# A change to a kernel

A Trainium2 kernel in Tile for eight cores. Each change is traced through the code before it is run; then its result is given, and at the end why.

## The inputs

From the reference program:

~~~python
kernel_name = 'mk_recurrent_d1_jaxref_r2_96d178'
~~~

The reference program's inputs, by name, type and shape, before any split over the cores:

~~~text
L0_attn_x: bfloat16 [8, 1024, 512]
L0_attn_local_qkv_w: bfloat16 [512, 384]
L0_attn_sparse_qkv_w: bfloat16 [512, 384]
L0_attn_memory_bank: bfloat16 [64, 128]
L0_attn_memory_proj_w: bfloat16 [512, 128]
L0_attn_mem_out_w: bfloat16 [256, 128]
L0_attn_mem_out_b: bfloat16 [128]
L0_attn_pred_in_w: bfloat16 [512, 128]
L0_attn_pred_in_b: bfloat16 [128]
L0_attn_pred1_w: bfloat16 [128, 256]
L0_attn_pred1_b: bfloat16 [256]
L0_attn_pred2_w: bfloat16 [256, 128]
L0_attn_pred2_b: bfloat16 [128]
L0_attn_warboss_w: bfloat16 [512, 512]
L0_attn_warboss_b: bfloat16 [512]
L0_ffn_w1: bfloat16 [512, 2048]
L0_ffn_b1: bfloat16 [2048]
L0_ffn_w2: bfloat16 [2048, 512]
L0_ffn_b2: bfloat16 [512]
~~~

## The kernel

This version passes the check below.

~~~python
import concourse.tile as tile
from concourse import libnrt, mybir
from concourse.masks import make_identity
BF = mybir.dt.bfloat16
F32 = mybir.dt.float32
I32 = mybir.dt.int32
ALU = mybir.AluOpType
ACTF = mybir.ActivationFunctionType
AX = mybir.AxisListType
T = 1024
D = 512
H = 128
NT = T // 128
SCALE = float(H) ** -0.5
KTOP = 102
NCNT = 5
NA = 5
def input_shard_spec():
    return {"L0_attn_x": (("core_a", "core_b", "hbm"), None, None)}
def kernel(tc, ins, outs):
    nc = tc.nc
    out = outs[0]
    I = {k[3:]: v for k, v in ins.items()}
    x = I["attn_x"]
    import contextlib
    es = contextlib.ExitStack()
    with es:
        cst = es.enter_context(tc.tile_pool(name="cst", bufs=1))
        wk = es.enter_context(tc.tile_pool(name="wk", bufs=2))
        ps = es.enter_context(tc.psum_pool(name="ps", bufs=2))
        dr = es.enter_context(tc.tile_pool(name="dr", bufs=1, space=_dram()))
        def ct(shape, dt=BF, name=None):
            return cst.tile(shape, dt, name=name, tag=name)
        xt = [ct([128, D], BF, f"x{i}") for i in range(NT)]
        for i in range(NT):
            (nc.sync if i % 2 == 0 else nc.scalar).dma_start(out=xt[i][:], in_=x[0, i * 128:(i + 1) * 128, :])
        def load(shape, name, src, eng=nc.sync):
            t = ct(shape, BF, name)
            eng.dma_start(out=t[:], in_=src)
            return t
        def chunks(w):
            return w.rearrange("(c p) n -> p c n", p=128)
        wqkv_s = load([128, 4, 384], "wqkvs", chunks(I["attn_sparse_qkv_w"]))
        wpi = load([128, 4, 128], "wpi", chunks(I["attn_pred_in_w"]))
        bsm = ct([128, 5], BF, "bsm")
        for j, k in enumerate(["attn_pred_in_b", "attn_mem_out_b", "attn_pred2_b"]):
            nc.sync.dma_start(out=bsm[:, j:j + 1], in_=I[k].rearrange("(p c) -> p c", c=1))
        nc.sync.dma_start(out=bsm[:, 3:5], in_=I["attn_pred1_b"].rearrange("(c p) -> p c", p=128))
        wp1 = load([128, 256], "wp1", I["attn_pred1_w"][:, :])
        wqkv_l = load([128, 4, 384], "wqkvl", chunks(I["attn_local_qkv_w"]))
        b1 = load([128, 16], "b1", I["ffn_b1"].rearrange("(c p) -> p c", p=128))
        w1 = [load([128, 4, 512], f"w1_{j}", chunks(I["ffn_w1"][:, j * 512:(j + 1) * 512])) for j in range(4)]
        wmem = load([128, 4, 128], "wmem", chunks(I["attn_memory_proj_w"]))
        mb = load([64, 128], "mb", I["attn_memory_bank"][:, :])
        mo = load([128, 2, 128], "mo", chunks(I["attn_mem_out_w"]))
        wp2 = load([128, 2, 128], "wp2", chunks(I["attn_pred2_w"]))
        w2 = [load([128, 4, 512], f"w2_{j}", chunks(I["ffn_w2"][j * 512:(j + 1) * 512, :])) for j in range(4)]
        wb = load([128, 4, 512], "wb", chunks(I["attn_warboss_w"]))
        b2r = load([128, 512], "b2r", I["ffn_b2"][:].partition_broadcast(128))
        wbr = load([1, 512], "wbr", I["attn_warboss_b"].rearrange("(p n) -> p n", p=1))
        ident = ct([128, 128], BF, "ident")
        make_identity(nc, ident[:])
        ones1 = ct([128, 1], BF, "ones1")
        nc.gpsimd.memset(ones1[:], 1.0)
        onesr = ct([1, 128], BF, "onesr")
        nc.gpsimd.memset(onesr[:], 1.0)
        halfc = ct([128, 8], F32, "halfc")
        nc.gpsimd.memset(halfc[:], 0.5)
        nhalf = ct([128, 8], F32, "nhalf")
        nc.gpsimd.memset(nhalf[:], -0.5)
        mone = ct([128, 8], F32, "mone")
        nc.gpsimd.memset(mone[:], -1.0)
        iota8 = ct([128, 8], F32, "iota8")
        for j in range(8):
            nc.gpsimd.memset(iota8[:, j:j + 1], float(j))
        xnT = ct([128, 4, T], BF, "xnT")
        def layernorm(i):
            st = wk.tile([128, 6], F32, name="st")
            mv = wk.tile([128, 2], F32, name="mv")
            nc.vector.bn_stats(out=st[:], in_=xt[i][:])
            nc.vector.bn_aggr(out=mv[:], in_=st[:])
            rs = wk.tile([128, 2], F32, name="rs")
            nc.gpsimd.tensor_scalar(rs[:, 1:2], mv[:, 1:2], 1e-5, None, ALU.add)
            nc.gpsimd.tensor_tensor(out=rs[:, 0:1], in0=rs[:, 1:2], in1=nhalf[:, 0:1], op=ALU.pow)
            xn = wk.tile([128, D], BF, name="xn")
            nc.vector.tensor_scalar(xn[:], xt[i][:], mv[:, 0:1], rs[:, 0:1], ALU.subtract, ALU.mult)
            tp = ps.tile([128, NT, 128], BF, name="at", tag="at")
            for c in range(4):
                nc.tensor.transpose(tp[:, c, :], xn[:, c * 128:(c + 1) * 128], ident[:])
            nc.scalar.copy(out=xnT[:, :, i * 128:(i + 1) * 128], in_=tp[:, 0:4, :])
        def proj_half(dst, w_ap, n, evac):
            p = ps.tile([128, 512], F32, name="mm", tag="mm")
            for c in range(4):
                nc.tensor.matmul(p[:], w_ap(c), xnT[:, c, n * 512:(n + 1) * 512], start=c == 0, stop=c == 3)
            evac(dst[:, n * 512:(n + 1) * 512], p[:])
        qs, ks = ct([128, T], BF, "qs"), ct([128, T], BF, "ks")
        ql, kl = ct([128, T], BF, "ql"), ct([128, T], BF, "kl")
        h1 = ct([128, T], BF, "h1")
        h2 = ct([128, 2, T], BF, "h2")
        xp = ct([128, T], BF, "xp")
        kn = ct([128, NT, 132], BF, "kn")
        combT = ct([128, 4, T], BF, "combT")
        nc.gpsimd.memset(kn[:, :, 128:129], 1.0)
        def vscale(o, i):
            nc.vector.tensor_scalar(o, i, SCALE, None, ALU.mult)
        def vcopy(o, i):
            nc.vector.tensor_copy(out=o, in_=i)
        for n in range(2):
            for i in range(n * 4, n * 4 + 4):
                layernorm(i)
            proj_half(ks, lambda c: wqkv_s[:, c, 128:256], n, lambda o, i: nc.scalar.copy(out=o, in_=i))
            proj_half(qs, lambda c: wqkv_s[:, c, 0:128], n, vscale)
            tp = ps.tile([128, NT, 128], BF, name="at", tag="at")
            for j in range(4):
                nc.tensor.transpose(tp[:, j, :], ks[:, (n * 4 + j) * 128:(n * 4 + j + 1) * 128], ident[:])
            nc.scalar.copy(out=kn[:, n * 4:n * 4 + 4, 0:128], in_=tp[:, 0:4, :])
        pc = ps.tile([128, 512], F32, name="mm", tag="mm")
        for i in range(NT):
            nc.tensor.matmul(pc[:, 0:129], kn[:, i, 0:128], kn[:, i, 0:129], start=i == 0, stop=i == NT - 1)
        C = ct([128, 132], BF, "C")
        nc.vector.tensor_scalar(C[:, 0:129], pc[:, 0:129], 1.0 / T, None, ALU.mult)
        cq = ct([128, T], BF, "cq")
        for n in range(2):
            p = ps.tile([128, 512], F32, name="mm", tag="mm")
            sl = slice(n * 512, (n + 1) * 512)
            nc.tensor.matmul(p[:], C[:, 0:128], qs[:, sl], start=True, stop=True)
            nc.vector.tensor_tensor(out=cq[:, sl], in0=p[:], in1=qs[:, sl], op=ALU.mult)
        pm = ps.tile([128, 512], F32, name="mm", tag="mm")
        for i in range(NT):
            sl = slice(i * 128, (i + 1) * 128)
            nc.tensor.matmul(pm[:, i:i + 1], cq[:, sl], ones1[:], start=True, stop=True)
            nc.tensor.matmul(pm[:, 8 + i:9 + i], qs[:, sl], C[:, 128:129], start=True, stop=True)
        mom = ct([128, 16], F32, "mom")
        nc.vector.tensor_copy(out=mom[:], in_=pm[:, 0:16])
        sd = ct([128, 8], F32, "sd")
        t0 = ct([128, 8], F32, "t0")
        nc.gpsimd.tensor_tensor(out=sd[:], in0=mom[:, 8:16], in1=mom[:, 8:16], op=ALU.mult)
        nc.gpsimd.tensor_tensor(out=sd[:], in0=mom[:, 0:8], in1=sd[:], op=ALU.subtract)
        nc.gpsimd.tensor_scalar(sd[:], sd[:], 1e-12, None, ALU.max)
        nc.gpsimd.tensor_tensor(out=sd[:], in0=sd[:], in1=halfc[:], op=ALU.pow)
        nc.gpsimd.tensor_scalar(t0[:], sd[:], 1.2816, None, ALU.mult)
        nc.gpsimd.tensor_tensor(out=t0[:], in0=t0[:], in1=mom[:, 8:16], op=ALU.add)
        negm = ct([128, NT], F32, "negm")
        Pt = [ct([128, T], F32, f"P{i}") for i in range(NT)]
        kth, pick, fix = (ct([128, NT], F32, n) for n in ("kth", "pick", "fix"))
        nc.gpsimd.memset(fix[:], 0.0)
        fb = ct([128, T], F32, "fb")
        fb8 = ct([128, 8], F32, "fb8")
        den = ct([128, 2 * NT], F32, "den")
        def scores(q, k, i):
            s = ps.tile([128, T], F32, name="S", tag="S")
            for n in range(2):
                nc.tensor.matmul(s[:, n * 512:(n + 1) * 512], q[:, i * 128:(i + 1) * 128], k[:, n * 512:(n + 1) * 512], start=True, stop=True)
            return s
        junk_a = ct([128, T], BF, "junk_a")
        gp = nc.gpsimd
        class Search:
            def __init__(self, i0, G):
                self.i0, self.G = i0, G
                self.s = {}
                self.cols = slice(i0, i0 + G)
                self.X = ct([128, 3, G], F32, f"X{i0}")
                self.B = ct([128, 2, 2, G], F32, f"B{i0}")
                self.M = ct([128, 3, 1, G], F32, f"M{i0}")
                self.W = ct([128, 2, 2, G], F32, f"W{i0}")
                self.V = ct([128, 4, G], F32, f"V{i0}")
                self.best = ct([128, 2, G], F32, f"best{i0}")
                self.tau = ct([128, G], F32, f"tau{i0}")
                self.g9 = ct([128, G], F32, f"g9{i0}")
                self.idx = ct([128, G], I32, f"idx{i0}")
                self.ridx = ct([128, G], F32, f"ridx{i0}")
                self.fidx = ct([128, G], F32, f"fidx{i0}")
                self.miss = ct([128, G], BF, f"miss{i0}")
                self.count = ct([1, 1], I32, f"count{i0}")
                self.flags = ct([1, 128 * G], BF, f"flags{i0}")
            def scores(self, j):
                i = self.i0 + j
                self.s[j] = scores(qs, ks, i)
                nc.vector.tensor_reduce(out=negm[:, i:i + 1], in_=self.s[j][:], axis=AX.X, op=ALU.max, negate=True)
            def weights(self, j):
                i = self.i0 + j
                nc.scalar.activation(out=Pt[i][:], in_=self.s[j][:], func=ACTF.Exp, bias=negm[:, i:i + 1], scale=1.0)
            def init(self):
                gp.tensor_scalar(self.g9[:], sd[:, self.cols], 9.0 / 360.0, None, ALU.mult)
                gp.tensor_tensor(out=self.X[:, 0, :], in0=t0[:, self.cols], in1=negm[:, self.cols], op=ALU.add)
            def step(self, it, between={}):
                G, X, B, M, W, V = self.G, self.X, self.B, self.M, self.W, self.V
                nc.scalar.activation(out=X[:, 2, :], in_=X[:, 0, :], func=ACTF.Exp)
                for j in range(G):
                    nc.scalar.activation(out=junk_a[:], in_=Pt[self.i0 + j][:], func=ACTF.Sign, scale=-1.0,
                                         bias=X[:, 2, j:j + 1], accum_out=X[:, 1, j:j + 1])
                    for f in between.get(j, ()):
                        f()
                if it == 0:
                    gp.tensor_scalar(V[:, 0, :], X[:, 1, :], -829.0, None, ALU.add)
                    gp.tensor_tensor(out=V[:, 0, :], in0=V[:, 0, :], in1=self.g9[:], op=ALU.mult)
                    for side in range(2):
                        gp.tensor_tensor(out=B[:, side, 0, :], in0=X[:, 0, :], in1=V[:, 0, :], op=ALU.subtract)
                        gp.tensor_scalar(B[:, side, 1, :], X[:, 1, :], -8.0, 9 * 829.0, ALU.mult, ALU.add)
                gp.tensor_scalar(M[:, 1, 0, :], X[:, 1, :], 829.0, None, ALU.is_lt)
                gp.tensor_scalar(M[:, 0:3:2, 0, :], X[:, 1:2, :].to_broadcast([128, 2, G]), 829.0, None, ALU.is_ge)
                gp.tensor_tensor(out=W[:], in0=X[:, 0:2, :].unsqueeze(1).to_broadcast([128, 2, 2, G]), in1=M[:, 1:3, :, :].to_broadcast([128, 2, 2, G]), op=ALU.mult)
                gp.tensor_tensor(out=B[:], in0=B[:], in1=M[:, 0:2, :, :].to_broadcast([128, 2, 2, G]), op=ALU.mult)
                gp.tensor_tensor(out=B[:], in0=B[:], in1=W[:], op=ALU.add)
                if it < NCNT - 1:
                    gp.tensor_tensor(out=W[:, 0, :, :], in0=B[:, 1, :, :], in1=B[:, 0, :, :], op=ALU.subtract)
                    gp.tensor_scalar(V[:, 0, :], W[:, 0, 1, :], 1.0, None, ALU.max)
                    gp.tensor_tensor(out=V[:, 0, :], in0=V[:, 0, :], in1=mone[:, 0:G], op=ALU.pow)
                    gp.tensor_scalar(V[:, 1, :], B[:, 0, 1, :], -1.0, 829.0, ALU.mult, ALU.add)
                    gp.tensor_tensor(out=V[:, 1, :], in0=V[:, 1, :], in1=W[:, 0, 0, :], op=ALU.mult)
                    gp.tensor_tensor(out=V[:, 3, :], in0=V[:, 1, :], in1=V[:, 0, :], op=ALU.mult)
                    gp.tensor_tensor(out=X[:, 0, :], in0=B[:, 0, 0, :], in1=V[:, 3, :], op=ALU.add)
                    return
                gp.tensor_scalar(M[:, 0, 0, :], B[:, 0, 1, :], 821.5, None, ALU.is_ge)
                gp.tensor_scalar(M[:, 1, 0, :], B[:, 0, 1, :], 821.5, None, ALU.is_lt)
                gp.tensor_tensor(out=B[:], in0=B[:], in1=M[:, 0:2, :, :].to_broadcast([128, 2, 2, G]), op=ALU.mult)
                gp.tensor_tensor(out=self.best[:], in0=B[:, 0, :, :], in1=B[:, 1, :, :], op=ALU.add)
                nc.scalar.activation(out=self.tau[:], in_=self.best[:, 0, :], func=ACTF.Exp)
                gp.tensor_scalar(self.ridx[:], self.best[:, 1, :], 0.5, -411.25, ALU.mult, ALU.add)
                gp.tensor_copy(out=self.idx[:], in_=self.ridx[:])
                gp.tensor_copy(out=self.fidx[:], in_=self.idx[:])
                gp.tensor_scalar(V[:, 0, :], self.best[:, 1, :], 821.5, None, ALU.is_lt)
                gp.tensor_scalar(V[:, 1, :], self.best[:, 1, :], 836.5, None, ALU.is_gt)
                gp.tensor_tensor(out=self.miss[:], in0=V[:, 0, :], in1=V[:, 1, :], op=ALU.add)
            def tally(self):
                nc.scalar.dma_start(out=self.flags[:].rearrange("o (p g) -> o p g", g=self.G), in_=self.miss[:])
            def rescue(self):
                G = self.G
                nc.vector.tensor_reduce(out=self.count[:], in_=self.flags[:], axis=AX.X, op=ALU.max)
                rv = nc.values_load(self.count[0:1, 0:1], engines=(mybir.EngineType.DVE,), min_val=0, max_val=128)
                with tc.If(rv > 0):
                    for j in range(G):
                        i = self.i0 + j
                        src = Pt[i]
                        for r in range((KTOP - 1) // 8):
                            nc.vector.max(out=fb8[:], in_=src[:])
                            nc.vector.match_replace(out=fb[:], in_to_replace=fb8[:], in_values=src[:], imm_value=-1.0)
                            src = fb
                        nc.vector.max(out=fb8[:], in_=src[:])
                        nc.vector.tensor_copy(out=fix[:, i:i + 1], in_=fb8[:, (KTOP - 1) % 8:(KTOP - 1) % 8 + 1])
            def finish(self, j):
                i = self.i0 + j
                mk = wk.tile([128, T], F32, name="mk", tag="mk", bufs=1)
                nc.vector.scalar_tensor_tensor(out=mk[:], in0=Pt[i][:], scalar=self.tau[:, j:j + 1], in1=Pt[i][:], op0=ALU.is_lt, op1=ALU.mult)
                m8 = wk.tile([128, 16], F32, name="m8")
                nc.vector.max(out=m8[:, 0:8], in_=mk[:])
                nc.vector.scalar_tensor_tensor(out=m8[:, 8:16], in0=iota8[:], scalar=self.fidx[:, j:j + 1], in1=m8[:, 0:8], op0=ALU.is_equal, op1=ALU.mult, accum_out=pick[:, i:i + 1])
            def settle(self, j):
                i = self.i0 + j
                nc.vector.tensor_tensor(out=kth[:, i:i + 1], in0=pick[:, i:i + 1], in1=fix[:, i:i + 1], op=ALU.max)
        v = ct([128, NT, 256], BF, "v")
        def other_projections():
            for n in range(2):
                proj_half(kl, lambda c: wqkv_l[:, c, 128:256], n, vcopy)
                proj_half(ql, lambda c: wqkv_l[:, c, 0:128], n, vscale)
        def values():
            for i in range(0, NT, 2):
                p = ps.tile([128, 512], F32, name="mm", tag="mm")
                for k in range(2):
                    for h, w in enumerate((wqkv_l, wqkv_s)):
                        for c in range(4):
                            nc.tensor.matmul(p[:, k * 256 + h * 128:k * 256 + (h + 1) * 128], xnT[:, c, (i + k) * 128:(i + k + 1) * 128],
                                             w[:, c, 256:384], start=c == 0, stop=c == 3)
                vcopy(v[:, i:i + 2, :], p[:].rearrange("p (k f) -> p k f", k=2))
        def prediction_out():
            for n in range(2):
                sl = slice(n * 512, (n + 1) * 512)
                p = ps.tile([128, 512], F32, name="mm", tag="mm")
                for c in range(2):
                    nc.tensor.matmul(p[:], wp2[:, c, :], h2[:, c, sl], start=c == 0, stop=c == 1)
                nc.vector.tensor_scalar(combT[:, 3, sl], p[:], bsm[:, 2:3], None, ALU.add)
        hT = ct([128, 16, T], BF, "hT")
        def ffn1(n, w0, w1_):
            sl = slice(n * 512, (n + 1) * 512)
            for wc in range(w0, w1_):
                p = ps.tile([128, 512], F32, name="mm", tag="mm")
                for c in range(4):
                    nc.tensor.matmul(p[:], w1[wc // 4][:, c, (wc % 4) * 128:(wc % 4 + 1) * 128], xnT[:, c, sl], start=c == 0, stop=c == 3)
                nc.vector.tensor_scalar(hT[:, wc, sl], p[:], b1[:, wc:wc + 1], 0.0, ALU.add, ALU.max)
        mbT = ct([128, 64], BF, "mbT")
        mbo = ct([64, 128], BF, "mbo")
        mse = ct([128, NT, 64], F32, "mse")
        msm = ct([128, NT], F32, "msm")
        mss = ct([128, NT], F32, "mss")
        msb = ct([128, NT, 64], BF, "msb")
        mwT = ct([64, NT, 128], BF, "mwT")
        def memory_scores():
            for n in range(2):
                proj_half(xp, lambda c: wmem[:, c, :], n, vcopy)
            tp = ps.tile([128, NT, 128], BF, name="at", tag="at")
            nc.tensor.transpose(tp[:, 0, 0:64], mb[:], ident[0:64, 0:64])
            vcopy(mbT[:], tp[:, 0, 0:64])
            p = ps.tile([128, 512], F32, name="at", tag="at")
            nc.tensor.matmul(p[0:64, 0:128], mbT[:], mo[:, 1, :], start=True, stop=True)
            vcopy(mbo[:], p[0:64, 0:128])
            p = ps.tile([128, 512], F32, name="at", tag="at")
            for i in range(NT):
                nc.tensor.matmul(p[:, i * 64:(i + 1) * 64], xp[:, i * 128:(i + 1) * 128], mbT[:], start=True, stop=True)
            pv = p[:].rearrange("p (i m) -> p i m", m=64)
            nc.vector.tensor_reduce(out=msm[:], in_=pv, axis=AX.X, op=ALU.max)
            nc.vector.tensor_tensor(out=mse[:], in0=pv, in1=msm[:].unsqueeze(2).to_broadcast([128, NT, 64]), op=ALU.subtract)
        def memory_exp():
            nc.scalar.activation(out=mse[:], in_=mse[:], func=ACTF.Exp)
        def memory_out():
            nc.vector.tensor_reduce(out=mss[:], in_=mse[:], axis=AX.X, op=ALU.add)
            nc.vector.reciprocal(out=mss[:], in_=mss[:])
            nc.vector.tensor_tensor(out=msb[:], in0=mse[:], in1=mss[:].unsqueeze(2).to_broadcast([128, NT, 64]), op=ALU.mult)
            tp = ps.tile([128, NT, 128], BF, name="at", tag="at")
            for i in range(NT):
                nc.tensor.transpose(tp[0:64, i, :], msb[:, i, :], ident[:])
            vcopy(mwT[:], tp[0:64, :, :])
            for n in range(2):
                sl = slice(n * 512, (n + 1) * 512)
                p = ps.tile([128, 512], F32, name="mm", tag="mm")
                nc.tensor.matmul(p[:], mo[:, 0, :], xp[:, sl], start=True, stop=False)
                nc.tensor.matmul(p[:], mbo[:], mwT[:, n * 4:(n + 1) * 4, :], start=False, stop=True)
                nc.vector.tensor_scalar(combT[:, 2, sl], p[:], bsm[:, 1:2], None, ALU.add)
        rden = ct([128, 2 * NT], F32, "rden")
        nml = ct([128, NT], F32, "nml")
        class Attend:
            def __init__(self, head, i):
                self.head, self.i, self.col = head, i, head * NT + i
            def scores(self):
                i = self.i
                if self.head == 0:
                    self.s = scores(ql, kl, i)
                    nc.vector.tensor_reduce(out=nml[:, i:i + 1], in_=self.s[:], axis=AX.X, op=ALU.max, negate=True)
            def weights(self):
                i, c = self.i, self.col
                pb = wk.tile([128, T], BF, name="pb")
                if self.head == 0:
                    nc.scalar.activation(out=pb[:], in_=self.s[:], func=ACTF.Exp, bias=nml[:, i:i + 1], scale=1.0, accum_out=den[:, c:c + 1])
                else:
                    nc.vector.scalar_tensor_tensor(out=pb[:], in0=Pt[i][:], scalar=kth[:, i:i + 1], in1=Pt[i][:], op0=ALU.is_ge, op1=ALU.mult,
                                                   accum_out=den[:, c:c + 1])
                nc.vector.reciprocal(out=rden[:, c:c + 1], in_=den[:, c:c + 1])
                tag = "S" if c > NT + 4 else "at"
                self.tp = ps.tile([128, NT, 128], BF, name=tag, tag=tag)
                for j in range(NT):
                    nc.tensor.transpose(self.tp[:, j, :], pb[:, j * 128:(j + 1) * 128], ident[:])
            def product(self):
                h = self.head
                pT = wk.tile([128, NT, 128], BF, name="pT")
                nc.scalar.copy(out=pT[:], in_=self.tp[:])
                self.o = ps.tile([128, 512], F32, name="at", tag="at")
                for j in range(NT):
                    nc.tensor.matmul(self.o[:, 0:128], pT[:, j, :], v[:, j, h * 128:(h + 1) * 128], start=j == 0, stop=j == NT - 1)
            def done(self):
                c, i = self.col, self.i
                on = wk.tile([128, 128], BF, name="on")
                nc.scalar.activation(out=on[:], in_=self.o[:, 0:128], func=ACTF.Copy, scale=rden[:, c:c + 1])
                tp2 = ps.tile([128, NT, 128], BF, name="at", tag="at")
                nc.tensor.transpose(tp2[:, 0, :], on[:], ident[:])
                vcopy(combT[:, self.head, i * 128:(i + 1) * 128], tp2[:, 0, :])
        class Out:
            def __init__(self, i):
                self.i = i
            def ffn2(self):
                i = self.i
                pz = ps.tile([128, 512], F32, name="mm", tag="mm")
                for wc in range(16):
                    nc.tensor.matmul(pz[:], hT[:, wc, i * 128:(i + 1) * 128], w2[wc // 4][:, wc % 4, :], start=wc == 0, stop=wc == 15)
                self.z = wk.tile([128, 512], F32, name="z")
                nc.vector.tensor_tensor(out=self.z[:], in0=pz[:], in1=b2r[:], op=ALU.add)
            def gate(self):
                th = wk.tile([128, 512], F32, name="th", bufs=1)
                nc.scalar.activation(out=th[:], in_=self.z[:], func=ACTF.Tanh, scale=0.5)
                self.gg = ct([128, 512], BF, f"gg{self.i}")
                nc.vector.scalar_tensor_tensor(out=self.gg[:], in0=th[:], scalar=1.0, in1=self.z[:], op0=ALU.add, op1=ALU.mult)
            def final(self):
                i = self.i
                tag = "mm" if i > 4 else "at"
                pso = ps.tile([128, 512], F32, name=tag, tag=tag)
                nc.tensor.matmul(pso[:], onesr[:], wbr[:], start=True, stop=False)
                for c in (2, 3, 0, 1):
                    nc.tensor.matmul(pso[:], combT[:, c, i * 128:(i + 1) * 128], wb[:, c, :], start=False, stop=c == 1)
                so = wk.tile([128, 512], F32, name="so", bufs=1) if i % 2 else cq[:].bitcast(F32)
                nc.vector.scalar_tensor_tensor(out=so[:], in0=pso[:], scalar=0.5, in1=self.gg[:], op0=ALU.mult, op1=ALU.mult)
                (nc.vector if i == NT - 1 else nc.gpsimd).tensor_tensor(out=xt[i][:], in0=so[:], in1=xt[i][:], op=ALU.add)
        L = [Attend(0, i) for i in range(NT)]
        P = [Attend(1, i) for i in range(NT)]
        O = [Out(i) for i in range(NT)]
        NB = NT - NA
        S0, S1 = Search(0, NA), Search(NA, NB)
        def finish(i):
            S = S0 if i < NA else S1
            S.finish(i - S.i0)
            if i == S.i0:
                S.rescue()
            S.settle(i - S.i0)
        def prediction_in_pe():
            for n in range(2):
                proj_half(h1, lambda c: wpi[:, c, :], n, lambda o, i: nc.vector.tensor_scalar(o, i, bsm[:, 0:1], None, ALU.add))
        def prediction_in_act():
            for n in range(2):
                sl = slice(n * 512, (n + 1) * 512)
                for c in range(2):
                    p = ps.tile([128, 512], F32, name="at", tag="at")
                    nc.tensor.matmul(p[:], wp1[:, c * 128:(c + 1) * 128], h1[:, sl], start=True, stop=True)
                    nc.scalar.activation(out=h2[:, c, sl], in_=p[:], func=ACTF.Gelu, bias=bsm[:, 3 + c:4 + c], scale=1.0)
        todo = [(n, w) for n in range(2) for w in range(16)][8:]
        def ffn1_some(count):
            for n, w in todo[:count]:
                ffn1(n, w, w + 1)
            del todo[:count]
        recv = [dr.tile([8, 128, D], BF, name=f"recv{i}", tag=f"recv{i}") for i in range(NT)]
        cc = es.enter_context(tc.collective(replica_groups=[list(range(8))], shared_outs=[r[:] for r in recv], sems=NT))
        def gather(tiles):
            for arm in tc.SwitchCoreId([mybir.EngineType.Pool, mybir.EngineType.SP]):
                rank = arm.logical % 8
                base = arm.logical - rank
                def phys(r):
                    return libnrt.logical_to_physical_core_id(base + r, arm.node_id_4)
                root = phys(0)
                if rank == 0:
                    if tiles[0] == 0:
                        cc.wait_entry_barrier(synchronizes=[r[:] for r in recv])
                    inc = sum(bin(libnrt.get_dma_mask_from_physical(phys(r), root)).count("1") for r in range(1, 8))
                    for i in tiles:
                        rows = slice(i * 128, (i + 1) * 128)
                        nc.sync.dma_start(out=out[0, rows, :], in_=xt[i][:])
                        cc.wait_inc(cc.sems[i], inc, acquire=[recv[i][:]])
                        nc.sync.dma_start(out=out[1:8, rows, :], in_=recv[i][1:8])
                else:
                    pa = libnrt.PhysicalAddress.from_phys(root, node_id=arm.node_id_4)
                    for i in tiles:
                        cc.remote_dma(recv[i][rank], xt[i][:], remote_sem=cc.sems[i], pid=pa.pnc, routing_id=pa.rid,
                                      dma_engine_mask=libnrt.get_dma_mask_from_physical(arm.pa.phys, root))
        late = 5
        with tc.manual_schedule(engines={mybir.EngineType.Activation}):
            for j in range(NA):
                S0.scores(j)
                S0.weights(j)
            S0.init()
            prediction_in_pe()
            other_projections()
            values()
            ffn1(0, 0, 8)
            for k in range(10):
                if k < NB:
                    S1.scores(k)
                if 1 <= k <= 8:
                    L[k - 1].scores()
                if k == 3:
                    memory_scores()
                if 5 <= k < 5 + late:
                    finish(k - 5)
                last = (NA if k < 5 else NB) - 1
                between = {1: []}
                if 3 <= k:
                    between[1].append(L[k - 3].done)
                if k >= 7:
                    between[1].append(P[k - 7].done)
                if k == 4:
                    between[2] = [memory_exp]
                if 5 <= k:
                    between[0] = [O[k - 5].gate]
                (S0 if k < 5 else S1).step(k % 5, between)
                if k == 0:
                    prediction_in_act()
                if 2 <= k <= 9:
                    L[k - 2].product()
                if 6 <= k:
                    P[k - 6].product()
                if k == 4:
                    S0.tally()
                if k == 9:
                    S1.tally()
                if k < NB:
                    S1.weights(k)
                if k == NB - 1:
                    S1.init()
                if 1 <= k <= 8:
                    L[k - 1].weights()
                if 5 <= k < 5 + late:
                    P[k - 5].weights()
                if k == 5:
                    memory_out()
                    prediction_out()
                if k >= 8:
                    gather([k - 8])
                if k >= 7:
                    O[k - 7].final()
                ffn1_some(6)
                if k >= 2:
                    O[k - 2].ffn2()
            L[7].done()
            P[3].done()
        O[3].final()
        gather([2, 3])
        P[4].product()
        P[4].done()
        for i in range(late, NT):
            finish(i)
            P[i].weights()
            if i == late:
                O[5].gate()
                O[4].final()
                O[6].gate()
                O[7].gate()
        for i in range(late, NT):
            P[i].product()
            P[i].done()
            O[i].final()
            gather([4, 5] if i == late else [i])
def _dram():
    import concourse.bass as bass
    return bass.MemoryType.DRAM
~~~

## The check

Each version is built for the chip and then run in the instruction-level simulator with its race detector on. The run must end, and the outputs must be finite and agree with the reference within bounds. A version can fail by a data race, a semaphore race, a deadlock, NaN or inf, wrong values, a read of memory that it has not written, or a refusal by the build. The simulator fills memory that was never written with NaN and refuses most reads of bytes that still belong to an earlier tile. Tile gives a tile its slot at its first write; tiles of one tag take their slots in the order in which the code first writes them, while other ready work may be reordered; a deadlock over slots is found when the kernel is built.

## Change 1, to the kernel above

~~~diff
--- before.py
+++ after.py
@@ -447,10 +447,10 @@
                     finish(k - 5)
                 last = (NA if k < 5 else NB) - 1
                 between = {1: []}
-                if 3 <= k:
-                    between[1].append(L[k - 3].done)
-                if k >= 7:
-                    between[1].append(P[k - 7].done)
+                if 2 <= k:
+                    between[1].append(L[k - 2].done)
+                if k >= 6:
+                    between[1].append(P[k - 6].done)
                 if k == 4:
                     between[2] = [memory_exp]
                 if 5 <= k:
@@ -458,10 +458,6 @@
                 (S0 if k < 5 else S1).step(k % 5, between)
                 if k == 0:
                     prediction_in_act()
-                if 2 <= k <= 9:
-                    L[k - 2].product()
-                if 6 <= k:
-                    P[k - 6].product()
                 if k == 4:
                     S0.tally()
                 if k == 9:
@@ -474,35 +470,35 @@
                     L[k - 1].weights()
                 if 5 <= k < 5 + late:
                     P[k - 5].weights()
+                if 1 <= k <= 8:
+                    L[k - 1].product()
+                if 5 <= k < 5 + late:
+                    P[k - 5].product()
                 if k == 5:
                     memory_out()
                     prediction_out()
-                if k >= 8:
-                    gather([k - 8])
                 if k >= 7:
-                    O[k - 7].final()
+                    gather([k - 7])
+                if k >= 6:
+                    O[k - 6].final()
                 ffn1_some(6)
                 if k >= 2:
                     O[k - 2].ffn2()
-            L[7].done()
-            P[3].done()
-        O[3].final()
-        gather([2, 3])
-        P[4].product()
-        P[4].done()
+            P[4].done()
+        O[4].final()
+        gather([3, 4])
         for i in range(late, NT):
             finish(i)
             P[i].weights()
             if i == late:
                 O[5].gate()
-                O[4].final()
                 O[6].gate()
                 O[7].gate()
         for i in range(late, NT):
             P[i].product()
             P[i].done()
             O[i].final()
-            gather([4, 5] if i == late else [i])
+            gather([i])
 def _dram():
     import concourse.bass as bass
     return bass.MemoryType.DRAM
~~~

### Trace

1. The hunks in order.
 - Hunk 1: inside `between[1]`, `L[k-2].done` and `P[k-6].done` replace `L[k-3].done` and `P[k-7].done`. This touches `on`, PSUM tag `at`, `combT`.
 - Hunk 2: the products after `step` go away (`pT`, tag `at`).
 - Hunk 3: `L[k-1].product` and `P[k-5].product` now follow the two `weights` calls.
 - Hunk 3: `gather([k-7])` starts at k=7 and `O[k-6].final()` at k=6 (tag `at`, `cc.sems`, `xt`).
 - Hunk 3: after the loop come `P[4].done`, `O[4].final`, `gather([3, 4])`, then one gather per tile. No new tile, shape or operand appears.

2. Index coverage by hand.
 - L: weights and product at k=1..8 give L0..L7; done at k=2..9 gives L0..L7.
 - P: weights and product at k=5..9 give P0..P4; done at k=6..9 gives P0..P3, and P4 follows the loop. P5..P7 stay in the tail.
 - Finals: k=6..9 gives O0..O3, then O4, then O5..O7.
 - Gathers: k=7,8,9 give 0,1,2, then [3,4], then 5,6,7. Every index occurs exactly once.

3. Does a final read `combT` or `gg` too early? `O[k-6].final` reads heads 0 and 1 at tile k-6. At k=6, P0.done ran in this trip's `step` and L0.done at k=2. At k=9, P3.done is in the same trip. `gg0` comes from `O[k-5].gate` at k=5; `gg3` from k=8; `gg4` from k=9, before O4.final. `combT[:, 2]` and `combT[:, 3]` come from `memory_out` and `prediction_out` at k=5, before the first final at k=6. All writers precede in code, and Tile derives the dependences.

4. Does a gather send `xt[i]` before its add? k=7 gathers tile 0, whose final was at k=6; k=9 gathers tile 2, final at k=8; [3,4] follows O3.final (k=9) and O4.final. The sends read the finished tile.

5. Can semaphores collide? Each tile keeps its own `cc.sems[i]` and `recv[i]`; root waits once for `inc`, and seven ranks send once each. The test `tiles[0] == 0` still puts `wait_entry_barrier` in the first gather. The number of blocks goes from 6 to 7, but no arrival counter is shared between two of them. Senders wait on nothing from rank 0 after the barrier.

6. Slots of `at`, two of one bank each (S takes 4 banks, mm 2, at 2, all 8). First trips: k=1 writes tp_L0, the ACT copy to `pT` frees it, and o_L0 is held until `on` at k=2. At k=3 o_L1 holds one slot while `memory_scores` writes three `at` tiles in turn. Each is freed by Vector reads (`mbT`, `mbo`, then `msm` and `mse`), so the other slot suffices.

7. Middle trip k=5, the suspicious one. Order of first writes: tp2_L3, tp_L4, tp_P0, o_L4, o_P0, then the tile of `memory_out`. Both slots are now held by o_L4 and o_P0, which only `on` at k=6 reads. Can ACT reach those reads without `memory_out`? At k=6 ACT runs the exp of X, a Sign, `O[1].gate`, another Sign, then on_L4. Gate 1 needs z of O1, whose ffn2 was at k=3, before any mm tile of k=5. The search needs Pool results of the earlier step only. So on_L4 frees a slot, the memory transposes take it, `mwT` is copied, and the slot returns.

8. Does that wait block mm in a circle? `memory_out` may hold mm slots until `mwT` exists, and later mm tiles (prediction, O3.ffn2) queue behind. O3's z additionally needs gate 1 at k=6. ACT work up to on_L4 needs none of these. The chain is finite. O2's z needed gate 0 at k=5, whose z dates from k=2; nothing new stands before it except L3.product and L4's ordinary scores.

9. Finals on `at`: at k=6 the order is tp2_L4, tp2_P0, tp_L5, tp_P1, o_L5, o_P1, pso0. pso0 waits until on_L5 at k=7; ACT does not wait on pso0 for that. The next tile tp2_L5 needs o_P1 freed by on_P1, the next `done` on ACT. `on` has two buffers: on_L5 needs on_L4 freed by tp2_L4, which precedes tp_L5, whose pT copy precedes on ACT. No cycle. At k=9 only P4 is produced, so pso3 finds the second slot; then tp2_P4 and pso4 follow.

10. Does P.product on ACT at k=5 wait on something later on ACT? P0.weights on Vector needs `kth`, from `finish(0)`, from `tau` and the flags DMA. `S0.tally` is issued on ACT at k=4, earlier. P4.weights at k=9 likewise needs tile 4 of S0. S1's `rescue` still follows `S1.tally` at k=9.

11. Buffers of `pb` and `pT`: two each; at k=5 they hold one L and one P tile, freed by transposes and product matmuls whose o slots come free as the ACT copies empty tp_L4 and tp_P0. The `so` alias onto `cq` for even i is ordered by tracked accesses: O2 overwrites it after Pool's add for O0.

12. PSUM banks: could Tensor writes meet ACT reads in one bank? Each `at` tile owns a whole bank and its next owner waits for release. The Trainium skill's PSUM page demands guarding by bank and quadrant, and this reuse waits on the readers. Accumulation groups with `start=j == 0` are alone in their bank; no second group clears their bits.

13. Pool order: in the code, gather at k=7 comes after that trip's search operations. Its needed add for O0 depends on ACT work of k=7, which depends on Pool's step of k=6 only. No loop through the gather block appears.

14. Weighing: indices, producers and semaphores close. The riskiest new access is the `memory_out` transpose into `at` with both slots held by o_L4 and o_P0; `on` reading `self.o` at k=6, independent of memory, closes it. What remains is a residual slot-cycle risk, so a pass is forecast.

Verdict before the run: it passes the check (chance of passing: 85 in 100).

### Result

The version passed the check.

## Why change 1 passed

A near version deadlocked:

~~~text
concourse.bass_interp.DeadlockException: Deadlock detected!
Tile mm_1372 (needed by I-1373, InstMatmult from kernel.py::270) is waiting for a slot of tag 'mm' (without tag= or offset=, a tile's tag is its name) of pool 'ps' (bufs=2); all of that tag's slots are held by mm_1364, mm_1368.
Tile at_1331 (needed by I-1332, InstMatmult from kernel.py::340) is waiting for a slot of tag 'at' (without tag= or offset=, a tile's tag is its name) of pool 'ps' (bufs=2); all of that tag's slots are held by at_1307, at_1319.
[cut]
~~~

From that version to this one:

~~~diff
--- before.py
+++ after.py
@@ -448,6 +448,6 @@
                 last = (NA if k < 5 else NB) - 1
                 between = {1: []}
-                if 3 <= k:
-                    between[1].append(L[k - 3].done)
+                if 2 <= k:
+                    between[1].append(L[k - 2].done)
                 if k >= 6:
                     between[1].append(P[k - 6].done)
@@ -459,6 +459,4 @@
                 if k == 0:
                     prediction_in_act()
-                if 2 <= k <= 9:
-                    L[k - 2].product()
                 if k == 4:
                     S0.tally()
@@ -473,4 +471,7 @@
                 if 5 <= k < 5 + late:
                     P[k - 5].weights()
+                if 1 <= k <= 8:
+                    L[k - 1].product()
+                if 5 <= k < 5 + late:
                     P[k - 5].product()
                 if k == 5:
@@ -484,5 +485,4 @@
                 if k >= 2:
                     O[k - 2].ffn2()
-            L[7].done()
             P[4].done()
         O[4].final()
~~~

The tightest place is tag `at` with its two slots. Tile gives slots in the code's write order (the check's stated rule), and `manual_schedule` keeps Activation in code order.

In the near version at k=5, `L[k - 2].product()` wrote o_L3, then L4.weights wrote its transposes, then P0.weights needed a third slot. o_L3 is freed only by the `on` copy of L3.done, and L4's tile only by its `pT` copy; both stand in trip 6 on Activation. Ahead of them stands P0's own `pT` copy of trip 5, which needs the third tile. That is a circle.

The message fits: at_1331 waits while at_1307 and at_1319 hold the slots. Counted from the line numbers of the diff, kernel.py::340 is the `nc.tensor.transpose(self.tp[:, j, :]` of `Attend.weights`, and kernel.py::270 is the matmul of `prediction_out`. Numbering tiles and instructions back from mm_1372 in code order gives mm_1368 and mm_1364 to `memory_out`, at_1331 to P0.weights, at_1319 to L4.weights and at_1307 to o_L3. `memory_out` keeps its two mm slots because its `mwT` transposes stand behind at_1331.

This version runs `L[k - 1].product()` right after the weights, so `nc.scalar.copy(out=pT[:], in_=self.tp[:])` frees L4's tile within the trip, before P0's copy. `between[1].append(L[k - 2].done)` has already released L3. o_L4 and o_P0 then hold the slots only until trip 6's two `done` calls, and Activation reaches these without `memory_out`.

On a chip. No chip run of this version is shown, and a pass in the simulator leaves that open.

The trace in hindsight. Step 7 with step 11 decided it: step 7 orders trip 5's tiles and reaches on_L4, and step 11 says the Activation copies empty tp_L4 and tp_P0. Step 9 is false in "tp2_L5 needs o_P1 freed by on_P1": at k=7 pso0 precedes tp2_L5 and is released by Vector's `so` operation, so either release gives a slot. Step 8 is false in "nothing new stands before it except L3.product and L4's ordinary scores": L2.done has also moved ahead of gate 0, into trip 4, while L4's scores stood before gate 0 already; the conclusion holds, as L2.done does not wait on gate 0. Step 14 names the `memory_out` transpose as riskiest; the near run puts the waiting tile earlier, at P0's weights, which step 14 does not name. The pass settles the doubt about slot cycles in steps 7 to 9.

To carry over. When software-pipelined stages share a two-slot PSUM tag and one engine is kept in code order, list the tag's first writes over one full trip and check that each release that stands on that engine comes before its first instruction that needs the tile waiting for that slot.
